# A change to a kernel

A Trainium2 kernel in raw Bass. Each change is traced through the code before it is run; then its result is given, and at the end why.

## The inputs

From the reference program:

~~~python
kernel_name = 'mk_vit_tower_postln_d2_tok_img1024_r4_f86a9c'
~~~

The reference program's inputs, by name, type and shape:

~~~text
x: float32 [32, 3, 96, 96]
L0_tok_W: float32 [256, 768]
L0_tok_b: float32 [256]
L0_tok_cls_token: float32 [1, 1, 256]
L0_tok_pos_embedding: float32 [1, 37, 256]
L0_attn_q_heads: float32 [256, 256]
L0_attn_k_heads: float32 [256, 256]
L0_attn_v_heads: float32 [256, 256]
L0_attn_output_proj: float32 [256, 256]
L0_ffn_Wr: float32 [8, 256]
L0_ffn_We: float32 [8, 256, 256]
L1_attn_w_q: float32 [16, 64, 256]
L1_attn_w_k: float32 [16, 64, 256]
L1_attn_w_v: float32 [16, 64, 256]
L1_attn_w_o: float32 [1024, 256]
L1_ffn_w_gate: float32 [1024, 256]
L1_ffn_w_up: float32 [1024, 256]
L1_ffn_w_down: float32 [256, 1024]
~~~

## The kernel

This version passes the check below. Parts that the changes do not touch are left out, as marked.

~~~python
from contextlib import ExitStack
import numpy as np
import concourse.bass as bass
from concourse import mybir
F32 = mybir.dt.float32
F32R = mybir.dt.float32r
BF16 = mybir.dt.bfloat16
U32 = mybir.dt.uint32
ALU = mybir.AluOpType
ACT = mybir.ActivationFunctionType
AX = mybir.AxisListType
B, SIDE, PATCH, CH = 32, 96, 16, 3
PER_SIDE = SIDE // PATCH
S = PER_SIDE * PER_SIDE + 1
D = 256
PD = CH * PATCH * PATCH
IMG = 3
GT = IMG * S
NG = -(-B // IMG)
KP = PD // 128
KD = D // 128
H = 16
QUADS = 4
# ... lines 24 to 26 left out
KO = W1 // 128
E = 8
CAP = int(S * 2 / E * 1.5) + 1
FF = 1024
KF = FF // 128
EPS = 1e-5
MASKED = -1e30
WARM_UP = 20
ROUND = 1.5 * 2.0 ** 23
def fillings(kind, numbers, ahead=0):
    return [(kind, u, ahead) for u in numbers]
A_SLOTS = (fillings("s0", (2, 3)) + fillings("p0", range(QUADS)) + fillings("o0", (0,)) + fillings("t0", (0,))
           + fillings("y0", (0,)) + fillings("h1t", (0,)) + fillings("tok", (0,), 1) + fillings("logit", (0,))
           + fillings("moe", (0,)) + fillings("place", (0,)) + fillings("moe", (1, 2, 3)) + fillings("qk0", (0,), 1)
           + fillings("v0", (0,), 1) + fillings("s0", (0, 1), 1))
B_SLOTS = (fillings("qk1", (3,)) + fillings("v1", (0,)) + fillings("s1", range(QUADS)) + fillings("v1", (1,))
# ... lines 43 to 45 left out
A_BANKS, B_BANKS = 3, 5
assert len(A_SLOTS) % A_BANKS == 0 and len(B_SLOTS) % B_BANKS == 0
KINDS = list(dict.fromkeys(k for k, _, _ in A_SLOTS + B_SLOTS))
FILLS = {k: [x for x, _, _ in A_SLOTS + B_SLOTS].count(k) for k in KINDS}
def vit_tower(nc, xp, consts, pos, cls, tokb, tokw, qk0w, v0w, o0w, wr, we, qk1w, v1w, o1w, wg, wu, wd, out):
    ctx = ExitStack()
    with ctx:
        def sb(name, shape, dt=F32):
            return ctx.enter_context(nc.sbuf_tensor(name, shape, dt))
        def sem(name):
            return ctx.enter_context(nc.semaphore(name))
# ... lines 57 to 64 left out
        before_b = sb("before_b", [GT, GT], BF16)
        ones = sb("ones", [128, 128])
        eps_t = sb("eps_t", [128, 1])
        mhalf = sb("mhalf", [128, 1])
# ... lines 69 to 111 left out
        top_atf = sb("top_atf", [GT, 2])
        first = sb("first", [GT, E])
        second = sb("second", [GT, E])
        chosen = sb("chosen", [GT, E], BF16)
        gap = sb("gap", [GT, 1])
        egap = sb("egap", [GT, 1])
        esum = sb("esum", [GT, 1])
        share = sb("share", [GT, 1])
        gate1 = sb("gate1", [GT, E])
        gate2 = sb("gate2", [GT, E])
        gates = sb("gates", [GT, E])
        acc = sb("acc", [GT, D])
        h2 = sb("h2", [GT, D])
        h2t = sb("h2t", [128, KD, GT])
        h2t_hi = sb("h2t_hi", [128, KD, GT], F32R)
        h2t_lo = sb("h2t_lo", [128, KD, GT], F32R)
        space1 = sb("space1", [128, 2 * H * GT + H * (D1 + 1) + W1 + 2 * 8 * GT])
        at = 0
        p1 = space1[0:GT, at:at + H * GT].rearrange("p (h t) -> p h t", h=H)
        at += H * GT
        p1t = space1[0:GT, at:at + H * GT].rearrange("p (h t) -> p h t", h=H)
        at += H * GT
        v1 = space1[0:GT, at:at + H * (D1 + 1)].rearrange("p (h d) -> p h d", h=H)
        at += H * (D1 + 1)
        o1 = space1[0:GT, at:at + W1]
        at += W1
        q1 = space1[:, at:at + 8 * GT].rearrange("p (k t) -> p k t", k=8)
        at += 8 * GT
        k1 = space1[:, at:at + 8 * GT].rearrange("p (k t) -> p k t", k=8)
        we_raw = space1[:, 0:4096]
        v1w_raw = space1[:, 4096:6144]
        up_raw = space1[:, 0:2048]
        down_raw = space1[:, 2048:4096]
        nmax1 = sb("nmax1", [GT, H])
        rsum1 = sb("rsum1", [GT, H])
        o1t_hi = sb("o1t_hi", [128, KO, GT], F32R)
        o1t_lo = sb("o1t_lo", [128, KO, GT], F32R)
        z1 = sb("z1", [GT, D])
        h3 = sb("h3", [GT, D])
        xmax = sb("xmax", [GT, 1])
        hleast = sb("hleast", [GT, 1])
        hstep127 = sb("hstep127", [GT, 1])
        xscale = sb("xscale", [GT, 1])
        xstep = sb("xstep", [GT, 1])
        xstep2 = sb("xstep2", [GT, 1])
        hstep = sb("hstep", [GT, 1])
        space2 = sb("space2", [128, 4096])
        relu = space2[0:GT, 0:1024].rearrange("p (u n) -> p u n", u=2)
        hid = space2[0:GT, 1024:2048].rearrange("p (u n) -> p u n", u=2)
        hidr = space2[0:GT, 2048:3072]
        hq = space2[0:GT, 3072:3584].bitcast(BF16)
        xr = space2[0:GT, 3584:3840]
        z2 = space2[0:GT, 3840:4096]
        o1w_raw = space2[:, 0:2048]
        gate_raw = space2[:, 2048:4096]
        ff_raw = (gate_raw, up_raw, down_raw)
        xq = sb("xq", [GT, D], BF16)
        xqt = sb("xqt", [128, KD, GT], BF16)
        hmax = sb("hmax", [GT, 2])
        hmax0 = sb("hmax0", [GT, 1])
        hsize = sb("hsize", [GT, 1])
        hscale = sb("hscale", [GT, 1])
        ystep = sb("ystep", [GT, 1])
        hqt = sb("hqt", [128, KF, GT], BF16)
        res = sb("res", [GT, D])
        stats = sb("stats", [GT, 4, 6])
        mv = sb("mv", [GT, 4, 2])
        lnv = sb("lnv", [GT, 4])
        rstd = sb("rstd", [GT, 4])
        banks = [ctx.enter_context(nc.psum_tensor(f"bank{i}", [128, 512], F32)) for i in range(8)]
        full = {k: sem("full_" + k) for k in KINDS}
        drained = {k: sem("drained_" + k) for k in KINDS if k not in ("s0", "s1", "y0", "gu")}
        w_in = {k: sem("in_" + k) for k in
                ["const", "tok", "l0", "wr", "we", "qk1", "v1", "o1", "gate", "up", "down"]}
        part_hi, part_lo = sem("part_hi"), sem("part_lo")
        h1t_parts, h2t_parts, t1_hi = sem("h1t_parts"), sem("h2t_parts"), sem("t1_hi")
        x_ready = sem("x_ready")
        out_done = sem("out_done")
        posb_sum = sem("posb_sum")
        ones_ready = sem("ones_ready")
        tables_ready = sem("tables_ready")
        wabs_ready, wmean_ready = sem("wabs_ready"), sem("wmean_ready")
        winv_ready, gu_sq_ready, gu_size_ready = sem("winv_ready"), sem("gu_sq_ready"), sem("gu_size_ready")
        wclip, wround, wq_ready = sem("wclip"), sem("wround"), sem("wq_ready")
        wsum_full = sem("wsum_full")
        nmax_ready = [sem("nmax0_ready"), sem("nmax1_ready")]
        shifted = [sem("shifted0"), sem("shifted1")]
        probs = [sem("probs0"), sem("probs1")]
        rsum_ready = [sem("rsum0_ready"), sem("rsum1_ready")]
        ln_stats = [sem(f"ln_stats{i}") for i in range(4)]
        ln_var = [sem(f"ln_var{i}") for i in range(4)]
        ln_log = [sem(f"ln_log{i}") for i in range(4)]
        ln_rstd = [sem(f"ln_rstd{i}") for i in range(4)]
        h1_ready, h2_ready, h3_ready, out_ready = sem("h1_ready"), sem("h2_ready"), sem("h3_ready"), sem("out_ready")
        z1_ready, z2_ready = sem("z1_ready"), sem("z2_ready")
        top_ready, at_ready, atf_ready = sem("top_ready"), sem("at_ready"), sem("atf_ready")
        onehot_ready, chosen_ready, gap_ready, egap_ready = sem("onehot_ready"), sem("chosen_ready"), sem("gap_ready"), sem("egap_ready")
        esum_ready, share_ready = sem("esum_ready"), sem("share_ready")
        gate1_ready, gate2_ready = sem("gate1_ready"), sem("gate2_ready")
        xmax_ready, xstep_ready, xscale_ready = sem("xmax_ready"), sem("xstep_ready"), sem("xscale_ready")
        hstep127_ready, hleast_ready = sem("hstep127_ready"), sem("hleast_ready")
        xstep2_ready, hstep_ready = sem("xstep2_ready"), sem("hstep_ready")
        xr_ready, xq_ready = sem("xr_ready"), sem("xq_ready")
        relu_ready, relu2_ready, hid_ready = sem("relu_ready"), sem("relu2_ready"), sem("hid_ready")
        hmax_ready, hmax0_ready, hsize_ready, hscale_ready = sem("hmax_ready"), sem("hmax0_ready"), sem("hsize_ready"), sem("hscale_ready")
        ystep_ready = sem("ystep_ready")
        hidr0_ready, hidr_ready, hq_ready = sem("hidr0_ready"), sem("hidr_ready"), sem("hq_ready")
        def bank_of(stage, kind, u=0):
            slots, n, base = (A_SLOTS, A_BANKS, 0) if stage == "A" else (B_SLOTS, B_BANKS, A_BANKS)
            return banks[base + [x[:2] for x in slots].index((kind, u)) % n]
        def drained_when(kind, u, g):
            if kind in ("s0", "s1"):
                return shifted[int(kind[1])], QUADS * g + u + 1
            if kind == "y0":
                return h1_ready, g + 1
            if kind == "moe":
                return drained["moe"], E * g + 2 * u + 2
            if kind == "gu":
                return (relu_ready, hid_ready)[u % 2], 2 * g + u // 2 + 1
            return drained[kind], FILLS[kind] * g + u + 1
        def claim(pe, stage, kind, u, g):
            slots, n = (A_SLOTS, A_BANKS) if stage == "A" else (B_SLOTS, B_BANKS)
            at = [x[:2] for x in slots].index((kind, u))
            turn = g - slots[at][2]
            while True:
                at -= n
                if at < 0:
                    at, turn = at + len(slots), turn - 1
                k, v, ahead = slots[at]
                if not isinstance(g, int):
                    pe.wait_ge(*drained_when(k, v, turn + ahead))
                elif turn + ahead >= NG:
                    continue
                elif turn + ahead >= 0:
                    pe.wait_ge(*drained_when(k, v, turn + ahead))
                return bank_of(stage, kind, u)
        def later(g):
            return not (isinstance(g, int) and g == 0)
        block = ctx.enter_context(nc.Block())
        @block.sync
        def _(sp):
            sp.dma_start(cst[:, :], consts).then_inc(w_in["const"], 16)
            sp.dma_start(pos_t[:, :, :], pos).then_inc(w_in["const"], 16)
            sp.dma_start(cls_t[:, :], cls).then_inc(w_in["const"], 16)
            sp.dma_start(tokb_t[:, :], tokb).then_inc(w_in["const"], 16)
            sp.dma_start(tokw_t[:, :, :], tokw).then_inc(w_in["tok"], 16)
            sp.dma_start(x_in[:, :, :], xp[0]).then_inc(x_ready, 16)
            sp.dma_start(qk0w_t[:, :, :], qk0w).then_inc(w_in["l0"], 16)
            sp.dma_start(v0w_t[:, :, :], v0w).then_inc(w_in["l0"], 16)
            sp.dma_start(o0w_t[:, :, :], o0w).then_inc(w_in["l0"], 16)
            sp.dma_start(wr_t[:, :, :], wr).then_inc(w_in["wr"], 16)
            sp.dma_start(we_raw, we).then_inc(w_in["we"], 16)
            sp.wait_ge(full["tok"], 1)
            sp.dma_start(x_in[:, :, :], xp[1]).then_inc(x_ready, 16)
            sp.dma_start(gate_raw, wg).then_inc(w_in["gate"], 16)
            sp.dma_start(v1w_raw, v1w).then_inc(w_in["v1"], 16)
            sp.dma_start(o1w_raw, o1w).then_inc(w_in["o1"], 16)
            sp.wait_ge(part_lo, 2)
            sp.dma_start(up_raw, wu).then_inc(w_in["up"], 16)
            sp.wait_ge(part_lo, 4)
            sp.dma_start(down_raw, wd).then_inc(w_in["down"], 16)
            sp.dma_start(qk1w_t[:, :, :], qk1w).then_inc(w_in["qk1"], 16)
            def store(g):
                sp.wait_ge(out_ready, g + 1)
                sp.dma_start(out[g], res[:, :]).then_inc(out_done, 16)
            with sp.Fori(1, NG - 1) as g:
                sp.wait_ge(full["tok"], g + 1)
                sp.dma_start(x_in[:, :, :], xp[g + 1]).then_inc(x_ready, 16)
                store(g - 1)
            store(NG - 2)
            store(NG - 1)
            sp.wait_ge(out_done, 16 * NG)
        @block.tensor
        def _(pe):
            def mm(o, l, r, first=True, last=True):
                return nc.tensor.matmul(o, l, r, start=first, stop=last)
            def mm_parts(o, l_hi, l_lo, r_hi, r_lo, first, last):
                mm(o, l_hi, r_hi, first, False)
                mm(o, l_hi, r_lo, False, False)
                return mm(o, l_lo, r_hi, False, last)
            def keep_warm(n):
                for _ in range(n):
                    mm(bank_of("A", "tok")[:, 0:128], ones[:, :], ones[:, :])
            def embed(g, halves=(0, 1)):
                if halves[0] == 0:
                    claim(pe, "A", "tok", 0, g)
                    pe.wait_ge(x_ready, 16 * g + 16)
                ps = bank_of("A", "tok")
                for m in halves:
                    for k in range(KP):
                        last = mm(ps[:, m * GT:(m + 1) * GT], tokw_t[:, k, m * 128:(m + 1) * 128], x_in[:, k, :],
                                  k == 0, k == KP - 1)
                if halves[-1] == KD - 1:
                    last.then_inc(full["tok"], 1)
            def project0(g, blocks=range(4)):
                if blocks[0] == 0:
                    claim(pe, "A", "qk0", 0, g)
                    pe.wait_ge(drained["tok"], g + 1)
                ps = bank_of("A", "qk0")
                for m in blocks:
                    for k in range(KD):
                        last = mm(ps[:, m * GT:(m + 1) * GT], qk0w_t[:, k, m * 128:(m + 1) * 128], h0t[:, k, :],
                                  k == 0, k == KD - 1)
                if blocks[-1] == 3:
                    last.then_inc(full["qk0"], 1)
            def values0(g):
                ps = claim(pe, "A", "v0", 0, g)
                for k in range(KD):
                    last = mm(ps[0:GT, 0:D], h0t[:, k, :], v0w_t[:, k, :], k == 0, k == KD - 1)
                last.then_inc(full["v0"], 1)
            def mask(ps):
                mm(ps[0:GT, 0:4 * GT], ident_b[0:GT, 0:GT], mask_b[:, :, :], True, False)
            def scores0(g, j):
                ps = claim(pe, "A", "s0", j, g)
                if j == 0:
                    pe.wait_ge(drained["qk0"], g + 1)
                mask(ps)
                for i in range(4):
                    r = slice(32 * j, 32 * j + 32)
                    last = mm(ps[0:GT, i * GT:(i + 1) * GT], q0[r, i % 2, i // 2, :], k0[r, i // 2, :], False, i == 3)
                last.then_inc(full["s0"], 1)
            def flip_probs(g, layer, j):
                ps = claim(pe, "AB"[layer], f"p{layer}", j, g)
                pe.wait_ge(probs[layer], QUADS * g + j + 1)
                src = (p0, p1)[layer]
                for i in range(4):
                    last = nc.tensor.transpose(ps[0:GT, i * GT:(i + 1) * GT], src[:, 4 * j + i, :], ident[0:GT, 0:GT])
                last.then_inc(full[f"p{layer}"], 1)
            def mix0(g, j):
                if j == 0:
                    claim(pe, "A", "o0", 0, g)
                    pe.wait_ge(drained["v0"], g + 1)
                ps = bank_of("A", "o0")
                pe.wait_ge(drained["p0"], QUADS * g + j + 1)
                for h in range(4 * j, 4 * j + 4):
                    last = mm(ps[0:GT, h * (D0 + 1):(h + 1) * (D0 + 1)], p0t[:, h, :], v0[:, h, :])
                if j == QUADS - 1:
                    last.then_inc(full["o0"], 1)
            def out0_flip(g):
                ps = claim(pe, "A", "t0", 0, g)
                pe.wait_ge(drained["o0"], g + 1)
                for k in range(KD):
                    last = nc.tensor.transpose(ps[:, k * GT:(k + 1) * GT], o0[:, k * 128:(k + 1) * 128], ident[0:GT, 0:GT])
                last.then_inc(full["t0"], 1)
            def out0(g):
                ps = claim(pe, "A", "y0", 0, g)
                pe.wait_ge(drained["t0"], g + 1)
                for k in range(KD):
                    mm(ps[0:GT, 0:D], o0t[:, k, :], o0w_t[:, k, :], k == 0, False)
                for k in range(KD):
                    last = mm(ps[0:GT, k * 128:(k + 1) * 128], h0t[:, k, :], ident, False, k == KD - 1)
                last.then_inc(full["y0"], 1)
            def h1_flip(g):
                ps = claim(pe, "A", "h1t", 0, g)
                pe.wait_ge(h1_ready, g + 1)
                for k in range(KD):
                    last = nc.tensor.transpose(ps[:, k * GT:(k + 1) * GT], h1[:, k * 128:(k + 1) * 128], ident[0:GT, 0:GT])
                last.then_inc(full["h1t"], 1)
            def route(g):
                ps = claim(pe, "A", "logit", 0, g)
                pe.wait_ge(drained["h1t"], g + 1)
                for k in range(KD):
                    last = mm(ps[0:GT, 0:E], h1t[:, k, :], wr_t[:, k, :], k == 0, k == KD - 1)
                last.then_inc(full["logit"], 1)
            def experts(g, u):
                ps = claim(pe, "A", "moe", u, g)
                if u == 0:
                    pe.wait_ge(h1t_parts, g + 1)
                c = slice(u * 512, (u + 1) * 512)
                for k in range(KD):
                    last = mm_parts(ps[0:GT, :], h1t_hi[:, k, :], h1t_lo[:, k, :], we_hi[:, k, c], we_lo[:, k, c],
                                    k == 0, k == KD - 1)
                last.then_inc(full["moe"], 1)
            def places(g):
                ps = claim(pe, "A", "place", 0, g)
                pe.wait_ge(chosen_ready, g + 1)
                mm(ps[0:GT, 0:E], before_b[:, :], chosen[:, :]).then_inc(full["place"], 1)
            def h2_flip(g):
                ps = claim(pe, "B", "h2t", 0, g)
                pe.wait_ge(h2_ready, g + 1)
                for k in range(KD):
                    last = nc.tensor.transpose(ps[:, k * GT:(k + 1) * GT], h2[:, k * 128:(k + 1) * 128], ident[0:GT, 0:GT])
                last.then_inc(full["h2t"], 1)
            def project1(g, u):
                ps = claim(pe, "B", "qk1", u, g)
                if u == 0:
                    pe.wait_ge(drained["h2t"], g + 1)
                for m in range(4):
                    for k in range(KD):
                        c = (4 * u + m) * 128
                        last = mm(ps[:, m * GT:(m + 1) * GT], qk1w_t[:, k, c:c + 128], h2t[:, k, :], k == 0, k == KD - 1)
                last.then_inc(full["qk1"], 1)
            def values1(g, u):
                ps = claim(pe, "B", "v1", u, g)
                if u == 0:
                    pe.wait_ge(h2t_parts, g + 1)
                c = slice(u * 512, (u + 1) * 512)
                for k in range(KD):
                    last = mm_parts(ps[0:GT, :], h2t_hi[:, k, :], h2t_lo[:, k, :], v1w_hi[:, k, c], v1w_lo[:, k, c],
                                    k == 0, k == KD - 1)
                last.then_inc(full["v1"], 1)
            def scores1(g, j):
                ps = claim(pe, "B", "s1", j, g)
                pe.wait_ge(drained["qk1"], 4 * g + 2 * (j // 2) + 2)
                mask(ps)
                r = slice(64 * (j % 2), 64 * (j % 2) + 64)
                for i in range(4):
                    t = 4 * (j // 2) + i
                    last = mm(ps[0:GT, i * GT:(i + 1) * GT], q1[r, t, :], k1[r, t, :], False, i == 3)
                last.then_inc(full["s1"], 1)
            def mix1(g, j):
                ps = claim(pe, "B", "o1", j, g)
                if j == 0:
                    pe.wait_ge(drained["v1"], 2 * g + 2)
                pe.wait_ge(drained["p1"], QUADS * g + j + 1)
                for i in range(4):
                    h = 4 * j + i
                    last = mm(ps[0:GT, i * (D1 + 1):(i + 1) * (D1 + 1)], p1t[:, h, :], v1[:, h, :])
                last.then_inc(full["o1"], 1)
            def out1_flip(g, u):
                ps = claim(pe, "B", "t1", u, g)
                pe.wait_ge(drained["o1"], QUADS * g + 2 * u + 2)
                for i in range(4):
                    c = (4 * u + i) * 128
                    last = nc.tensor.transpose(ps[:, i * GT:(i + 1) * GT], o1[:, c:c + 128], ident[0:GT, 0:GT])
                last.then_inc(full["t1"], 1)
            def out1(g, half):
                ps = claim(pe, "B", "y1", 0, g) if half == 0 else bank_of("B", "y1")
                pe.wait_ge(drained["t1"], 2 * g + half + 1)
                for k in range(4 * half, 4 * half + 4):
                    last = mm_parts(ps[0:GT, 0:D], o1t_hi[:, k, :], o1t_lo[:, k, :], o1w_hi[:, k, :], o1w_lo[:, k, :],
                                    k == 0, k == KO - 1)
                if half:
                    last.then_inc(full["y1"], 1)
            def xq_flip(g):
                ps = claim(pe, "B", "xqt", 0, g)[:, :].bitcast(BF16)
                pe.wait_ge(xq_ready, g + 1)
                for k in range(KD):
                    last = nc.tensor.transpose(ps[:, k * 112:k * 112 + GT], xq[:, k * 128:(k + 1) * 128], ident_b[0:GT, 0:GT])
                last.then_inc(full["xqt"], 1)
            def gate_up(g, u):
                ps = claim(pe, "B", "gu", u, g)
                if u == 0:
                    pe.wait_ge(drained["xqt"], g + 1)
                    pe.wait_ge(wq_ready, 3)
                w = (gate_q, up_q)[u % 2]
                for k in range(KD):
                    last = mm(ps[0:GT, :], xqt[:, k, :], w[:, k, (u // 2) * 512:(u // 2) * 512 + 512], k == 0, k == KD - 1)
                last.then_inc(full["gu"], 1)
            def hq_flip(g, u):
                ps = claim(pe, "B", "hqt", u, g)[:, :].bitcast(BF16)
                pe.wait_ge(hq_ready, 2 * g + u + 1)
                for i in range(4):
                    c = (4 * u + i) * 128
                    last = nc.tensor.transpose(ps[:, i * 112:i * 112 + GT], hq[:, c:c + 128], ident_b[0:GT, 0:GT])
                last.then_inc(full["hqt"], 1)
            def down(g):
                ps = claim(pe, "B", "down", 0, g)
                pe.wait_ge(drained["hqt"], 2 * g + 2)
                for k in range(KF):
                    last = mm(ps[0:GT, 0:D], hqt[:, k, :], down_q[:, k, :], k == 0, k == KF - 1)
                last.then_inc(full["down"], 1)
            def sum_sizes():
                pe.wait_ge(wabs_ready, 3)
                mm(bank_of("B", "s1")[:, 0:3], ones[:, :], wabs[:, :]).then_inc(wsum_full, 1)
            def stage_a(g):
                embed(g)
                pe.wait_ge(w_in["l0"], 48)
                project0(g)
                values0(g)
                pe.wait_ge(tables_ready, 6)
                for j in range(QUADS):
                    scores0(g, j)
                for j in range(QUADS):
                    flip_probs(g, 0, j)
                for j in range(QUADS):
                    mix0(g, j)
                out0_flip(g)
                out0(g)
                sum_sizes()
                h1_flip(g)
                embed(g + 1)
                pe.wait_ge(w_in["wr"], 16)
                route(g)
                pe.wait_ge(part_lo, 4)
                experts(g, 0)
                places(g)
                experts(g, 1)
                experts(g, 2)
                experts(g, 3)
                project0(g + 1)
                values0(g + 1)
                scores0(g + 1, 0)
                scores0(g + 1, 1)
                h2_flip(g)
                pe.wait_ge(w_in["qk1"], 16)
                for u in range(3):
                    project1(g, u)
            def stage_b(g):
                project1(g, 3)
                values1(g, 0)
                for j in range(QUADS):
                    scores1(g, j)
                values1(g, 1)
                for j in range(QUADS):
                    flip_probs(g, 1, j)
                mix1(g, 0)
                mix1(g, 1)
                out1_flip(g, 0)
                mix1(g, 2)
                mix1(g, 3)
                out1(g, 0)
                out1_flip(g, 1)
                out1(g, 1)
                keep_warm(0)
                xq_flip(g)
                for u in range(4):
                    gate_up(g, u)
                keep_warm(0)
                for u in range(2):
                    hq_flip(g, u)
                down(g)
            def both(a, b, more=True):
                scores0(a, 2)
                scores0(a, 3)
                project1(b, 3)
                flip_probs(a, 0, 0)
                values1(b, 0)
                flip_probs(a, 0, 1)
                for j in range(QUADS):
                    scores1(b, j)
                    if j < 2:
                        flip_probs(a, 0, 2 + j)
                    if j == 3:
                        values1(b, 1)
                    mix0(a, j)
                for j in range(QUADS):
                    flip_probs(b, 1, j)
                out0_flip(a)
                mix1(b, 0)
                mix1(b, 1)
                out0(a)
                out1_flip(b, 0)
                mix1(b, 2)
                mix1(b, 3)
                out1(b, 0)
                out1_flip(b, 1)
                h1_flip(a)
                if more:
                    embed(a + 1, (0,))
                route(a)
                if more:
                    embed(a + 1, (1,))
                experts(a, 0)
                places(a)
                out1(b, 1)
                experts(a, 1)
                experts(a, 2)
                experts(a, 3)
                if more:
                    project0(a + 1, (0, 1))
                xq_flip(b)
                if more:
                    project0(a + 1, (2, 3))
                for u in range(4):
                    gate_up(b, u)
                if more:
                    values0(a + 1)
                    scores0(a + 1, 0)
                else:
                    keep_warm(0)
                h2_flip(a)
                if more:
                    scores0(a + 1, 1)
                project1(a, 0)
                project1(a, 1)
                hq_flip(b, 0)
                hq_flip(b, 1)
                project1(a, 2)
                down(b)
            pe.wait_ge(ones_ready, 1)
            keep_warm(WARM_UP)
            pe.wait_ge(w_in["const"], 64)
            pe.wait_ge(w_in["tok"], 16)
            stage_a(0)
            pe.wait_ge(part_lo, 6)
            pe.wait_ge(wmean_ready, 1)
            both(1, 0)
            with pe.Fori(2, NG - 1) as g:
                both(g, g - 1)
            both(NG - 1, NG - 2, more=False)
            stage_b(NG - 1)
        @block.scalar
        def _(act):
            def copy(o, i, scale=1.0):
                return nc.scalar.activation(o, i, ACT.Copy, scale=scale)
            def rows(ps, n):
                return ps[:, 0:n * GT].rearrange("p (k t) -> p k t", k=n)
            def keep_qk0(g):
                act.wait_ge(full["qk0"], g + 1)
                ps = rows(bank_of("A", "qk0"), 4)
                for par in range(2):
                    nc.scalar.activation(q0[:, par, :, :], ps[:, 0:2, :], ACT.Copy, scale=parity[:, par:par + 1])
                copy(k0[:, :, :], ps[:, 2:4, :]).then_inc(drained["qk0"], 1)
            def keep_v0(g):
                act.wait_ge(full["v0"], g + 1)
                ps = bank_of("A", "v0")
                copy(v0[:, :, 0:D0], ps[0:GT, 0:D].rearrange("p (h d) -> p h d", h=H)).then_inc(drained["v0"], 1)
            def exponentials(g, layer, j):
                act.wait_ge(shifted[layer], QUADS * g + j + 1)
                p = (p0, p1)[layer][:, 4 * j:4 * j + 4, :]
                nc.scalar.activation(p, p, ACT.Exp).then_inc(probs[layer], 1)
            def keep_flipped(g, layer, j):
                act.wait_ge(full[f"p{layer}"], QUADS * g + j + 1)
                ps = bank_of("AB"[layer], f"p{layer}", j)
                copy((p0t, p1t)[layer][:, 4 * j:4 * j + 4, :], rows(ps, 4)[0:GT]).then_inc(drained[f"p{layer}"], 1)
            def keep_o0t(g):
                act.wait_ge(full["t0"], g + 1)
                copy(o0t[:, :, :], rows(bank_of("A", "t0"), KD)).then_inc(drained["t0"], 1)
            def keep_qk1(g, u):
                act.wait_ge(full["qk1"], 4 * g + u + 1)
                ps = rows(bank_of("B", "qk1", u), 4)
                dst = (q1, k1)[u % 2][:, 4 * (u // 2):4 * (u // 2) + 4, :]
                copy(dst, ps, D1 ** -0.5 if u % 2 == 0 else 1.0).then_inc(drained["qk1"], 1)
            def keep_v1(g, u):
                act.wait_ge(full["v1"], 2 * g + u + 1)
                ps = bank_of("B", "v1", u)
                copy(v1[:, 8 * u:8 * u + 8, 0:D1], ps[0:GT, :].rearrange("p (h d) -> p h d", h=8)).then_inc(drained["v1"], 1)
            def keep_flipped_rows(g, stage, kind, dst, hi):
                act.wait_ge(full[kind], g + 1)
                ps = rows(bank_of(stage, kind), KD)
                copy(dst, ps)
                copy(hi, ps).then_inc(drained[kind], 1)
            def keep_o1t_hi(g, u):
                act.wait_ge(full["t1"], 2 * g + u + 1)
                copy(o1t_hi[:, 4 * u:4 * u + 4, :], rows(bank_of("B", "t1", u), 4)).then_inc(t1_hi, 1)
            def weight_hi(w_hi, raw, c):
                copy(w_hi[:, c], raw[:, c]).then_inc(part_hi, 1)
            def gap_exp(g):
                act.wait_ge(gap_ready, g + 1)
                nc.scalar.activation(egap[:, :], gap[:, :], ACT.Exp).then_inc(egap_ready, 1)
            def round_x(g):
                act.wait_ge(xscale_ready, g + 1)
                nc.scalar.activation(xr[:, :], h3[:, :], ACT.Identity, scale=xscale[:, :], bias=magic_t[0:GT, :]).then_inc(xr_ready, 1)
            def keep_xqt(g):
                act.wait_ge(full["xqt"], g + 1)
                ps = bank_of("B", "xqt")[:, :].bitcast(BF16)[:, 0:KD * 112].rearrange("p (k t) -> p k t", k=KD)
                copy(xqt[:, :, :], ps[:, :, 0:GT]).then_inc(drained["xqt"], 1)
            def relu_gate(g, half):
                act.wait_ge(full["gu"], 4 * g + 2 * half + 1)
                if later(g):
                    act.wait_ge(hid_ready, 2 * g)
                nc.scalar.activation(relu[:, half, :], bank_of("B", "gu", 2 * half)[0:GT, :], ACT.Relu).then_inc(relu_ready, 1)
                act.wait_ge(relu_ready, 2 * g + half + 1)
                nc.scalar.activation(relu[:, half, :], relu[:, half, :], ACT.Square).then_inc(relu2_ready, 1)
            def round_h1(g):
                act.wait_ge(hscale_ready, g + 1)
                nc.scalar.activation(hidr[:, 512:1024], hid[:, 1, :], ACT.Identity, scale=hscale[:, :],
                                     bias=magic_t[0:GT, :]).then_inc(hidr_ready, 1)
            def keep_hqt(g, u):
                act.wait_ge(full["hqt"], 2 * g + u + 1)
                ps = bank_of("B", "hqt", u)[:, :].bitcast(BF16)[:, 0:4 * 112].rearrange("p (k t) -> p k t", k=4)
                copy(hqt[:, 4 * u:4 * u + 4, :], ps[:, :, 0:GT]).then_inc(drained["hqt"], 1)
            def ternary_round(i):
                act.wait_ge(winv_ready, 1)
                nc.scalar.activation(ff_raw[i], ff_raw[i], ACT.Identity, scale=winv[:, i:i + 1], bias=magic_t[:, :]).then_inc(wround, 1)
            def stage_a(g):
                keep_qk0(g)
                keep_v0(g)
                act.wait_ge(w_in["we"], 16)
                for j in range(QUADS):
                    weight_hi(we_part[0], we_raw, slice(1024 * j, 1024 * j + 1024))
                    exponentials(g, 0, j)
                for j in range(QUADS):
                    keep_flipped(g, 0, j)
                act.wait_ge(w_in["v1"], 16)
                weight_hi(v1w_part[0], v1w_raw, slice(0, 2048))
                act.wait_ge(w_in["o1"], 16)
                weight_hi(o1w_part[0], o1w_raw, slice(0, 2048))
                keep_o0t(g)
                ternary_round(0)
                keep_flipped_rows(g, "A", "h1t", h1t[:, :, :], h1t_hi[:, :, :])
                ternary_round(1)
                gap_exp(g)
                ternary_round(2)
                keep_qk0(g + 1)
                keep_v0(g + 1)
                keep_flipped_rows(g, "B", "h2t", h2t[:, :, :], h2t_hi[:, :, :])
                act.wait_ge(part_lo, 5)
                for u in range(3):
                    keep_qk1(g, u)
                exponentials(g + 1, 0, 0)
                exponentials(g + 1, 0, 1)
            def stage_b(g):
                keep_qk1(g, 3)
                keep_v1(g, 0)
                for j in range(QUADS):
                    exponentials(g, 1, j)
                keep_v1(g, 1)
                for j in range(QUADS):
                    keep_flipped(g, 1, j)
                for u in range(2):
                    keep_o1t_hi(g, u)
                round_x(g)
                keep_xqt(g)
                relu_gate(g, 0)
                relu_gate(g, 1)
                round_h1(g)
                keep_hqt(g, 0)
                keep_hqt(g, 1)
            def both(a, b, more=True):
                exponentials(a, 0, 2)
                keep_qk1(b, 3)
                keep_flipped(a, 0, 0)
                exponentials(a, 0, 3)
                keep_flipped(a, 0, 1)
                keep_v1(b, 0)
                for j in range(QUADS):
                    if j < 2:
                        keep_flipped(a, 0, 2 + j)
                    exponentials(b, 1, j)
                keep_v1(b, 1)
                for j in range(QUADS):
                    keep_flipped(b, 1, j)
                keep_o0t(a)
                keep_o1t_hi(b, 0)
                keep_o1t_hi(b, 1)
                keep_flipped_rows(a, "A", "h1t", h1t[:, :, :], h1t_hi[:, :, :])
                gap_exp(a)
                round_x(b)
                keep_xqt(b)
                if more:
                    keep_qk0(a + 1)
                relu_gate(b, 0)
                relu_gate(b, 1)
                if more:
                    keep_v0(a + 1)
                keep_flipped_rows(a, "B", "h2t", h2t[:, :, :], h2t_hi[:, :, :])
                round_h1(b)
                keep_qk1(a, 0)
                keep_qk1(a, 1)
                keep_hqt(b, 0)
                keep_hqt(b, 1)
                keep_qk1(a, 2)
                if more:
                    exponentials(a + 1, 0, 0)
                    exponentials(a + 1, 0, 1)
            act.wait_ge(w_in["const"], 64)
            act.wait_ge(tables_ready, 6)
            stage_a(0)
            both(1, 0)
            with act.Fori(2, NG - 1) as g:
                both(g, g - 1)
            both(NG - 1, NG - 2, more=False)
            stage_b(NG - 1)
        @block.vector
        def _(dve):
            def keep_h0t(g):
                dve.wait_ge(full["tok"], g + 1)
                ps = bank_of("A", "tok")[:, 0:KD * GT].rearrange("p (k i s) -> p k i s", k=KD, i=IMG)
                for k in range(KD):
                    last = nc.vector.tensor_tensor(h0t[:, k, :].rearrange("p (i s) -> p i s", i=IMG), ps[:, k],
                                                   pos_t[:, k:k + 1, :].to_broadcast([128, IMG, S]), ALU.add)
                last.then_inc(drained["tok"], 1)
            def shift(g, layer, j):
                dve.wait_ge(full[f"s{layer}"], QUADS * g + j + 1)
                ps = bank_of("AB"[layer], f"s{layer}", j)[0:GT, 0:4 * GT].rearrange("p (h t) -> p h t", h=4)
                nm = (nmax0, nmax1)[layer][:, 4 * j:4 * j + 4]
                nc.vector.tensor_reduce(nm, ps, AX.X, ALU.max, negate=True).then_inc(nmax_ready[layer], 1)
                dve.wait_ge(nmax_ready[layer], QUADS * g + j + 1)
                nc.vector.tensor_tensor(
                    (p0, p1)[layer][:, 4 * j:4 * j + 4, :], ps, nm.unsqueeze(2).to_broadcast([GT, 4, GT]), ALU.add
                ).then_inc(shifted[layer], 1)
                dve.wait_ge(shifted[layer], QUADS * g + j + 1)
            def normalise(g, layer, j, heads, width, dst):
                kind = f"o{layer}"
                per = FILLS[kind]
                dve.wait_ge(full[kind], per * g + j + 1)
                ps = bank_of("AB"[layer], kind, j)[0:GT, 0:heads * (width + 1)].rearrange("p (h d) -> p h d", h=heads)
                rs = (rsum0, rsum1)[layer][:, heads * j:heads * (j + 1)]
                nc.vector.reciprocal(rs, ps[:, :, width]).then_inc(rsum_ready[layer], 1)
                dve.wait_ge(rsum_ready[layer], per * g + j + 1)
                nc.vector.tensor_tensor(dst.rearrange("p (h d) -> p h d", h=heads), ps[:, :, 0:width],
                                        rs.unsqueeze(2).to_broadcast([GT, heads, width]), ALU.mult).then_inc(drained[kind], 1)
            def variance(g, i, src):
                nc.vector.bn_stats(stats[:, i, :], src).then_inc(ln_stats[i], 1)
                dve.wait_ge(ln_stats[i], g + 1)
                dve.nop(nofuse=True)
                nc.vector.bn_aggr(mv[:, i, :], stats[:, i, :]).then_inc(ln_var[i], 1)
            def standardise(g, i, dst, src):
                dve.wait_ge(ln_var[i], g + 1)
                dve.wait_ge(ln_rstd[i], g + 1)
                return nc.vector.tensor_scalar(dst, src, mv[:, i, 0:1], rstd[:, i:i + 1], ALU.subtract, ALU.mult)
            def o1t_low(g, u):
                dve.wait_ge(t1_hi, 2 * g + u + 1)
                c = slice(4 * u, 4 * u + 4)
                ps = bank_of("B", "t1", u)[:, 0:4 * GT].rearrange("p (k t) -> p k t", k=4)
                nc.vector.tensor_tensor(o1t_lo[:, c, :], ps, o1t_hi[:, c, :].bitcast(F32), ALU.subtract).then_inc(drained["t1"], 1)
            def weight_lo(number, parts, raw, c):
                dve.wait_ge(part_hi, number)
                nc.vector.tensor_tensor(parts[1][:, c], raw[:, c], parts[0][:, c].bitcast(F32), ALU.subtract).then_inc(part_lo, 1)
            def norm0_front(g):
                dve.wait_ge(full["y0"], g + 1)
                variance(g, 0, bank_of("A", "y0")[0:GT, 0:D])
            def norm0_back(g):
                standardise(g, 0, h1[:, :], bank_of("A", "y0")[0:GT, 0:D]).then_inc(h1_ready, 1)
# ... lines 818 to 833 left out
            def gate_sum(g):
                dve.wait_ge(egap_ready, g + 1)
                nc.vector.tensor_scalar(esum[:, :], egap[:, :], 1.0, None, ALU.add).then_inc(esum_ready, 1)
                nc.vector.scalar_tensor_tensor(gate1[:, :], second[:, :], egap[:, :], first[:, :], ALU.mult, ALU.add).then_inc(gate1_ready, 1)
            def gate_share(g):
                dve.wait_ge(esum_ready, g + 1)
                nc.vector.reciprocal(share[:, :], esum[:, :]).then_inc(share_ready, 1)
            def gate_softmax(g):
                dve.wait_ge(share_ready, g + 1)
                dve.wait_ge(gate1_ready, g + 1)
                nc.vector.tensor_scalar(gate2[:, :], gate1[:, :], share[:, :], None, ALU.mult).then_inc(gate2_ready, 1)
            def gate_keep(g):
                dve.wait_ge(full["place"], g + 1)
                dve.wait_ge(gate2_ready, g + 1)
                nc.vector.scalar_tensor_tensor(gates[:, :], bank_of("A", "place")[0:GT, 0:E], float(CAP), gate2[:, :],
                                               ALU.is_lt, ALU.mult).then_inc(drained["place"], 1)
            def add_experts(g, u):
                dve.wait_ge(full["moe"], 4 * g + u + 1)
                if u == 0:
                    dve.wait_ge(drained["place"], g + 1)
                ps = bank_of("A", "moe", u)
                for i in range(2):
                    e = 2 * u + i
                    if e > 0:
                        dve.wait_ge(drained["moe"], E * g + e)
                    nc.vector.scalar_tensor_tensor(acc[:, :], ps[0:GT, i * D:(i + 1) * D], gates[:, e:e + 1],
                                                   (h1 if e == 0 else acc)[:, :], ALU.mult, ALU.add).then_inc(drained["moe"], 1)
            def norm1_front(g):
                dve.wait_ge(drained["moe"], E * g + E)
                variance(g, 1, acc[:, :])
            def norm1_back(g):
                standardise(g, 1, h2[:, :], acc[:, :]).then_inc(h2_ready, 1)
            def norm2_front(g):
                dve.wait_ge(full["y1"], g + 1)
                nc.vector.tensor_tensor(z1[:, :], bank_of("B", "y1")[0:GT, 0:D], h2[:, :], ALU.add).then_inc(drained["y1"], 1)
                dve.wait_ge(drained["y1"], g + 1)
                variance(g, 2, z1[:, :])
            def norm2_back(g):
                standardise(g, 2, h3[:, :], z1[:, :]).then_inc(h3_ready, 1)
            def x_max(g):
                dve.wait_ge(h3_ready, g + 1)
                nc.vector.tensor_reduce(xmax[:, :], h3[:, :], AX.X, ALU.max, apply_absolute_value=True).then_inc(xmax_ready, 1)
            def x_step(g):
                dve.wait_ge(xmax_ready, g + 1)
                nc.vector.tensor_scalar(xstep[:, :], xmax[:, :], EPS, 1.0 / 127.0, ALU.max, ALU.mult).then_inc(xstep_ready, 1)
            def x_scale(g):
                dve.wait_ge(xstep_ready, g + 1)
                nc.vector.reciprocal(xscale[:, :], xstep[:, :]).then_inc(xscale_ready, 1)
            def x_quantised(g):
                dve.wait_ge(xr_ready, g + 1)
                nc.vector.tensor_scalar(xq[:, :], xr[:, :], ROUND, 127.0, ALU.subtract, ALU.min).then_inc(xq_ready, 1)
            def h_step(g):
                nc.vector.tensor_tensor(xstep2[:, :], xstep[:, :], xstep[:, :], ALU.mult).then_inc(xstep2_ready, 1)
                dve.wait_ge(xstep2_ready, g + 1)
                nc.vector.scalar_tensor_tensor(hstep[:, :], xstep2[:, :], xstep[:, :], gu_size[0:GT, :], ALU.mult, ALU.mult).then_inc(hstep_ready, 1)
            def h_least(g):
                dve.wait_ge(hstep_ready, g + 1)
                nc.vector.tensor_scalar(hstep127[:, :], hstep[:, :], 127.0 / EPS, None, ALU.mult).then_inc(hstep127_ready, 1)
                dve.wait_ge(hstep127_ready, g + 1)
                nc.vector.reciprocal(hleast[:, :], hstep127[:, :]).then_inc(hleast_ready, 1)
            def hidden(g, half):
                dve.wait_ge(full["gu"], 4 * g + 2 * half + 2)
                dve.wait_ge(relu2_ready, 2 * g + half + 1)
                nc.vector.tensor_tensor(hid[:, half, :], relu[:, half, :], bank_of("B", "gu", 2 * half + 1)[0:GT, :], ALU.mult).then_inc(hid_ready, 1)
                dve.wait_ge(hid_ready, 2 * g + half + 1)
                nc.vector.tensor_reduce(hmax[:, half:half + 1], hid[:, half, :], AX.X, ALU.max, apply_absolute_value=True).then_inc(hmax_ready, 1)
            def h_size0(g):
                dve.wait_ge(hmax_ready, 2 * g + 1)
                dve.wait_ge(hleast_ready, g + 1)
                nc.vector.tensor_scalar(hmax0[:, :], hmax[:, 0:1], 1.0 / 127.0, hleast[:, :], ALU.mult, ALU.max).then_inc(hmax0_ready, 1)
            def h_scale(g):
                dve.wait_ge(hmax_ready, 2 * g + 2)
                dve.wait_ge(hmax0_ready, g + 1)
                nc.vector.tensor_scalar(hsize[:, :], hmax[:, 1:2], 1.0 / 127.0, hmax0[:, :], ALU.mult, ALU.max).then_inc(hsize_ready, 1)
                dve.wait_ge(hsize_ready, g + 1)
                nc.vector.reciprocal(hscale[:, :], hsize[:, :]).then_inc(hscale_ready, 1)
            def round_h0(g):
                dve.wait_ge(hscale_ready, g + 1)
                nc.vector.tensor_scalar(hidr[:, 0:512], hid[:, 0, :], hscale[:, :], ROUND, ALU.mult, ALU.add).then_inc(hidr0_ready, 1)
            def y_step(g):
                nc.vector.scalar_tensor_tensor(ystep[:, :], hsize[:, :], hstep[:, :], wmean[0:GT, 2:3], ALU.mult, ALU.mult).then_inc(ystep_ready, 1)
            def quantise_h(g, half):
                c = slice(half * 512, half * 512 + 512)
                dve.wait_ge((hidr0_ready, hidr_ready)[half], g + 1)
                nc.vector.tensor_scalar(hq[:, c], hidr[:, c], ROUND, 127.0, ALU.subtract, ALU.min).then_inc(hq_ready, 1)
            def norm3(g):
                dve.wait_ge(full["down"], g + 1)
                dve.wait_ge(ystep_ready, g + 1)
                nc.vector.scalar_tensor_tensor(z2[:, :], bank_of("B", "down")[0:GT, 0:D], ystep[:, :], h3[:, :],
                                               ALU.mult, ALU.add).then_inc(drained["down"], 1)
                dve.wait_ge(drained["down"], g + 1)
                variance(g, 3, z2[:, :])
                if later(g):
                    dve.wait_ge(out_done, 16 * g)
                standardise(g, 3, res[:, :], z2[:, :]).then_inc(out_ready, 1)
            def stage_a(g):
                keep_h0t(g)
                for j in range(QUADS):
                    shift(g, 0, j)
                    weight_lo(j + 1, we_part, we_raw, slice(1024 * j, 1024 * j + 1024))
                ternary_sum(0, "gate")
                ternary_sum(1, "up")
                normalise(g, 0, 0, H, D0, o0[:, :])
                ternary_sum(2, "down")
                weight_lo(5, v1w_part, v1w_raw, slice(0, 2048))
                norm0_front(g)
                ternary_sizes()
                norm0_back(g)
                weight_lo(6, o1w_part, o1w_raw, slice(0, 2048))
                ternary_keep(0)
                choose(g)
                gate_sum(g)
                gate_share(g)
                gate_softmax(g)
                keep_h0t(g + 1)
                gate_keep(g)
                for u in range(4):
                    add_experts(g, u)
                norm1_front(g)
                norm1_back(g)
                ternary_keep(1)
                shift(g + 1, 0, 0)
                shift(g + 1, 0, 1)
                ternary_keep(2)
# ... lines 958 to 1030 left out
            def ternary_sum(i, name):
                dve.wait_ge(w_in[name], 16)
                nc.vector.tensor_reduce(wabs[:, i:i + 1], ff_raw[i], AX.X, ALU.add, apply_absolute_value=True).then_inc(wabs_ready, 1)
            def ternary_sizes():
                dve.wait_ge(wsum_full, 1)
                nc.vector.tensor_scalar(wmean[:, :], bank_of("B", "s1")[:, 0:3], 1.0 / (D * FF), EPS, ALU.mult, ALU.max).then_inc(wmean_ready, 1)
                dve.wait_ge(wmean_ready, 1)
                nc.vector.reciprocal(winv[:, :], wmean[:, :]).then_inc(winv_ready, 1)
                nc.vector.tensor_tensor(gu_sq[:, :], wmean[:, 0:1], wmean[:, 0:1], ALU.mult).then_inc(gu_sq_ready, 1)
                dve.wait_ge(gu_sq_ready, 1)
                nc.vector.tensor_tensor(gu_size[:, :], gu_sq[:, :], wmean[:, 1:2], ALU.mult).then_inc(gu_size_ready, 1)
            def ternary_keep(i):
                dve.wait_ge(wround, i + 1)
                nc.vector.tensor_scalar(ff_raw[i], ff_raw[i], ROUND + 1.0, ROUND - 1.0, ALU.min, ALU.max).then_inc(wclip, 1)
                dve.wait_ge(wclip, i + 1)
                nc.vector.tensor_scalar(wq[:, i, :], ff_raw[i], ROUND, None, ALU.subtract).then_inc(wq_ready, 1)
# ... lines 1047 to 1060 left out
            dve.wait_ge(wq_ready, 3)
            nc.vector.memset(v1[:, :, D1:D1 + 1], 1.0)
            both(1, 0)
            with dve.Fori(2, NG - 1) as g:
                both(g, g - 1)
            both(NG - 1, NG - 2, more=False)
            stage_b(NG - 1)
        @block.gpsimd
        def _(pool):
            def deviation(g, i):
                pool.wait_ge(ln_var[i], g + 1)
                pool.nop(nofuse=True)
                nc.gpsimd.tensor_scalar(lnv[:, i:i + 1], mv[:, i, 1:2], EPS, None, ALU.add).then_inc(ln_log[i], 1)
                pool.wait_ge(ln_log[i], g + 1)
                nc.gpsimd.tensor_tensor(rstd[:, i:i + 1], lnv[:, i:i + 1], mhalf[0:GT, :], ALU.pow).then_inc(ln_rstd[i], 1)
            def low_part(g, kind, lo, hi, whole, ready):
                pool.wait_ge(drained[kind], g + 1)
                nc.gpsimd.tensor_tensor(lo[:, :, :], whole[:, :, :], hi[:, :, :].bitcast(F32), ALU.subtract).then_inc(ready, 1)
            def turn(a, b):
                deviation(a, 0)
                low_part(a, "h1t", h1t_lo, h1t_hi, h1t, h1t_parts)
                if b is not None:
                    deviation(b, 2)
                deviation(a, 1)
                low_part(a, "h2t", h2t_lo, h2t_hi, h2t, h2t_parts)
                if b is not None:
                    deviation(b, 3)
            nc.gpsimd.memset(ones[:, :], 1.0).then_inc(ones_ready, 1)
            pool.wait_ge(tables_ready, 6)
            turn(0, None)
            with pool.Fori(1, NG) as g:
                turn(g, g - 1)
            deviation(NG - 1, 2)
            deviation(NG - 1, 3)
_ORDER = ["xp", "consts", "pos", "cls", "tokb", "tokw", "qk0w", "v0w", "o0w", "wr", "we", "qk1w", "v1w", "o1w", "wg", "wu", "wd"]
def kernel(**inputs):
# ... lines 1097 to 1099 left out
    def rows(w, k):
        return np.ascontiguousarray(w.reshape(k, 128, -1).transpose(1, 0, 2))
    patches = a["x"].reshape(B, CH, PER_SIDE, PATCH, PER_SIDE, PATCH).transpose(0, 2, 4, 1, 3, 5).reshape(B, S - 1, PD)
    xs = np.zeros((NG * IMG, S, PD), patches.dtype)
    xs[:B, 1:] = patches
    xp = xs.reshape(NG, GT, KP, 128).transpose(0, 3, 2, 1)
    t = np.arange(GT)
    same = t[:, None] // S == t[None, :] // S
# ... lines 1108 to 1118 left out
    def pair(w, half):
        w = w.transpose(2, 0, 1)
        order = [8 * half + i + 4 * z for i in range(4) for z in range(2)]
        return w[:, order, :].reshape(D, -1)
# ... lines 1123 to 1144 left out
    for name in _ORDER:
        v = np.ascontiguousarray(data[name])
        arrays[f"in_{name}"] = v
        args.append(nc.dram_tensor(f"in_{name}", v.shape, mybir.dt.from_np(v.dtype), kind="ExternalInput").ap())
    out = nc.dram_tensor("tokens_out", (NG, GT, D), F32, kind="ExternalOutput").ap()
    vit_tower(nc, *args, out)
    r = _run(nc, [arrays], core_ids=[0])
    return r.results[0]["tokens_out"].reshape(NG * IMG, S, D)[:B]
~~~

## The check

Each version is built for the chip and then run in the instruction-level simulator with its race detector on. The run must end, and the outputs must be finite and agree with the reference within bounds. A version can fail by a data race, a semaphore race, a deadlock, NaN or inf, wrong values, a read of memory that it has not written, or a refusal by the build. The simulator fills memory that was never written with NaN and refuses most reads of bytes that still belong to an earlier tile. The race detector takes semaphore waits and drains, with what follows from them, as order. Queue order serves between TensorE's matmuls and transposes, except in the row-tile case below; on another engine it does not order a compute instruction's write after an earlier compute instruction's read, whatever the distance. It also counts as data races, when nothing orders them, two engines on one PSUM bank and 32-partition quadrant, reads included; two matmuls from different row tiles of one tiling mode into one bank and quadrant; and two Pool instructions in which different Q7 cores both read or both write the same 16 partitions, the cores being counted from each operand's start partition. A wait on an engine's compute instruction covers its earlier compute instructions. Most reads of SBUF or PSUM bytes last written under another tensor's name are refused, padding included.

## Change 1, to the kernel above

~~~diff
--- before.py
+++ after.py
@@ -523,11 +523,11 @@
                 out1(g, 0)
                 out1_flip(g, 1)
                 out1(g, 1)
-                keep_warm(0)
+                keep_warm(16)
                 xq_flip(g)
                 for u in range(4):
                     gate_up(g, u)
-                keep_warm(0)
+                keep_warm(12)
                 for u in range(2):
                     hq_flip(g, u)
                 down(g)
@@ -579,7 +579,7 @@
                     values0(a + 1)
                     scores0(a + 1, 0)
                 else:
-                    keep_warm(0)
+                    keep_warm(6)
                 h2_flip(a)
                 if more:
                     scores0(a + 1, 1)
~~~

### Trace

1. Hunk 1, PE `stage_b`: `keep_warm(0)` becomes `keep_warm(16)` before `xq_flip(g)`, and `keep_warm(12)` before the `hq_flip` loop. Hunk 2, PE `both`, the `else` of `if more`: `keep_warm(6)` before `h2_flip(a)`. Each call issues matmuls `mm(bank_of("A", "tok")[:, 0:128], ones[:, :], ones[:, :])`. No semaphore, shape or index changes.

2. Which bank is written? `A_SLOTS` in order: s0 2,3 at 0,1; p0 at 2 to 5; o0 6; t0 7; y0 8; h1t 9; tok 10; logit 11; moe0 12; place 13; moe1 to moe3 at 14 to 16; qk0 17; v0 18; s0 0,1 at 19, 20. That is 21 slots over 3 banks. `tok` is 10 % 3 = 1, so bank 1. Its other fillings are s0/3, p0/2, t0, place, moe3 (16 % 3 = 1) and s0/0 (19 % 3 = 1).

3. Operands: `ones` is [128, 128] F32, memset by Pool and waited for with `pe.wait_ge(ones_ready, 1)` at the start of PE. K = 128, M = 128, N = 128, inside one 2 KiB bank. The products are 128.0. Each matmul has start and stop, so nothing accumulates. Legal and finite; the same call already runs as `keep_warm(WARM_UP)`. Nothing later reads these sums.

4. Hunk 1 places run only for g = NG - 1 = 10 (NG = 11). Could DVE still be reading bank 1? Before `stage_b(10)`, `both(10, 9, more=False)` issued `h2_flip(10)`, which waits `pe.wait_ge(h2_ready, g + 1)`, value 11. That increment comes from `norm1_back`, behind `norm1_front`'s wait for `drained["moe"]` at E*g + E = 88. All eight reads of the moe banks are therefore finished. No A filling follows. Both places in `stage_b` are ordered, and their neighbours use B banks 3 to 7.

5. Hunk 2 runs once, with a = 10, b = 9. PE's order is `experts(10, 3)`, `xq_flip(9)`, `gate_up(9, 0..3)`, then six matmuls into bank 1, then `h2_flip(10)`. The last filling of bank 1 is moe3 of group 10, because the `more` branch, which would issue `scores0(a + 1, 0)`, is skipped.

6. Who reads it? `add_experts(10, 3)` waits `full["moe"]` at 44 and reads `ps[0:GT, i * D:(i + 1) * D]` for i = 0, 1, columns 0:256 and 256:512 on partitions 0 to 14. It raises `drained["moe"]` to 87 and 88. The new write covers columns 0:128 on all partitions, the same bank and quadrant as both reads.

7. Does a PE wait between `experts(10, 3)` and the new matmuls cover those reads? In the trips with `more`, `scores0(a + 1, 0)` at slot 19 claims slot 16, and `drained_when("moe", 3, g)` gives E*g + 8, the exact wait needed. `keep_warm` has no claim. Remaining waits: `xq_ready` 10, `drained["xqt"]` 10, `wq_ready` 3, and the B claims. Part of `B_SLOTS` is left out, but claims there name only B kinds, never moe.

8. Could `xq_ready` close it indirectly? A wait covers earlier DVE instructions, so it would if `add_experts(10, 3)` stood before `x_quantised(9)` on DVE. The DVE `both` is left out. Printed dependences do not impose that: `x_quantised(9)` needs `xr_ready`, from `round_x(9)`, from `xscale_ready`, from h3 of group 9, which depends on y1 of group 9. PE issues `out1(b, 1)` before `experts(a, 1)`, so this chain can finish while experts 1 to 3 still run. ACT's `keep_xqt(9)` has no link to moe.

9. The next matching wait, `h2_ready` 11 in `h2_flip(10)`, comes after the six matmuls, too late. Values are at stake too: an early write replaces part of expert 6's product with 128.0. The Trainium skill's PSUM page says the hardware does not arbitrate a TensorE write against a VectorE read in one bank and quadrant; it raises a collision.

10. Weighing: operands, bounds and the two places in `stage_b` close. The place in `both` lacks the claim that the sibling branch has; among printed lines nothing orders it after DVE's reads of moe3. The one unseen item is where DVE places `add_experts(a, 3)` relative to `x_quantised(b)`. No wait count changes, so a hang is not expected. The forecast is a data race on bank 1, met before any wrong value is compared.

Verdict before the run: it fails with a data race (chance of passing: 36 in 100).

### Result

The version failed with a data race.

~~~text
PsumBankConflict: PSUM bank conflict (core 0): DVE READ(bank1) and the earlier PE WRITE(bank1) both use PSUM bank 1, partitions 0-31, and nothing orders them: the earlier instruction is PE instruction #2770 and engine DVE is only synchronized with PE instructions through #2754.
Prior Instruction I-1397 :  PE Matmult out=[dt.float32@bank1_set:[[512, 128], [1, 128]]] in=[dt.float32@ones_set:[[128, 128], [1, 128]], dt.float32@ones_set:[[128, 128], [1, 128]]] start_tensor_calc=True stop_tensor_calc=True tile_size=(128, 128) tile_position=(0, 0) 
Current Instruction I-2792 : DVE TensorScalarPtr wait:S[drained_moe]>=86 out=[dt.float32@acc_set:[[256, 111], [1, 256]]] in=[dt.float32@bank1_set:[[512, 111], [1, 256]], dt.float32@gates_set+6:[[8, 111], [1, 1]], dt.float32@acc_set:[[256, 111], [1, 256]]] op0=AluOpType.mult reverse0=False op1=AluOpType.add reverse1=False apply_transpose=False is_tensor_scalar_addr=False is_scalar_tensor_tensor=True is_tensor_tensor_scan=False negate_second_output=False  update:S[drained_moe]++1
~~~

## Trying a fix

Step 7 found the missing order. I-1397 is a `keep_warm(6)` matmul, PE #2770; I-2792 is `add_experts(10, 3)` for e = 6, hence 86 = 8 * 10 + 6. DVE's order reaches only PE #2754. The repair must make PE wait for `drained["moe"]` at 88.

~~~diff
--- before.py
+++ after.py
@@ -580,4 +580,5 @@
                     scores0(a + 1, 0)
                 else:
+                    pe.wait_ge(*drained_when("moe", 3, a))
                     keep_warm(6)
                 h2_flip(a)
~~~

The wait puts the six matmuls after both DVE reads of moe3, and the count 88 is final. `h2_flip(10)` next already needs `h2_ready` 11, which follows the same 88, so the earlier wait should close no cycle. The two calls in `stage_b` come after that flip, when bank 1 is drained. A second hidden conflict there is the small remaining risk. Chance of passing: 95 in 100.

The patched version passed the check.

The run confirms that `pe.wait_ge(*drained_when("moe", 3, a))` clears the reported conflict; the patched version was not run on a chip. It cures the fault and keeps all three counts, 16, 12 and 6. It gives up the overlap of the six matmuls with `add_experts(10, 3)`. "The repair must make PE wait" is too strong: the matmuls could also go below `h2_flip(a)`. No other printed place needs mending.

## Why change 1 failed

The deciding rule is in the check's text and on the Trainium skill's PSUM page: two engines may not use one bank and 32-partition quadrant without order between them. Before the change, `keep_warm(0)` issued nothing, and where `more` is true the claim in `scores0(a + 1, 0)` waits on moe. A chip can be harmed: a write that lands before the read loses expert 6's columns 0:128, and a write that overlaps it raises `PSUM_COLLISION`.

The trace in hindsight. Steps 5 to 7 decided it. Step 6 is false on "partitions 0 to 14": `PER_SIDE` = 6, S = 37 and GT = 111, so the reads cover partitions 0 to 110, as the message shows. Step 3 is false on "Nothing later reads these sums": nothing keeps a later DVE read of columns 0:256 from meeting the written 0:128, as step 9 itself says. The doubt in step 8, about the left-out DVE order, is settled: the message finds DVE's read unordered with the write. Step 7 left part of `B_SLOTS` unread, and the result agrees with it. Step 10 is false on "The one unseen item": that part of `B_SLOTS` was unseen too, and a B claim need not name moe to give the order, since a wait on any DVE compute instruction placed after `add_experts(10, 3)` would also cover its reads. The message shows that no such wait stood before the matmuls. The counts 21 slots, 44, 87, 88 and 11 recount correctly. The pass of the patched version bears out step 4 for the two places in `stage_b`, which kept 16 and 12.

To carry over. When filler matmuls are turned on in a PSUM bank borrowed from a rotation, check at each call site which filling last used that bank and whether TensorE has waited for its last reader. A branch that skips the next claim also skips its wait.
